# A heterogeneous graph attention layer over typed nodes and edges

A Trainium2 kernel in raw Bass, and a series of changes to it. Each change is traced through the code, then its result is given.

A node phase walks blocks of 1024 rows: the sync engine loads `x` into a ring of four `xa` slots, the vector and gpsimd engines form layer-norm statistics, the scalar engine normalises, and the tensor engine adds per-type terms in PSUM; rows with their type, scales and biases go to `table`, and a default result goes to `out`. An edge phase then walks chunks of 512 edges: gpsimd gathers source and destination rows from `table`, the tensor engine projects them, and the vector engine carries a running maximum and running sums along each destination with scans. The finished row of each run is scattered into `out`. Each engine has its own program, written with `steps`, which unrolls eight steps, loops in groups of four and unrolls the rest. Only named semaphores order the engines, raised through `then_inc` or `sem_inc` and awaited through `after` or `wait_ge`; in the two phases most counts grow with the block or chunk number.

## The inputs

The reference program's inputs, by name, type and shape:

~~~text
x: float32 [50000, 128]
src: int32 [25000]
dst: int32 [25000]
edge_type_4: int32 [25000]
node_type_3: int32 [50000]
L0_gnn_Wk: float32 [3, 128, 128]
L0_gnn_bk: float32 [3, 128]
L0_gnn_Wq: float32 [3, 128, 128]
L0_gnn_bq: float32 [3, 128]
L0_gnn_Wv: float32 [3, 128, 128]
L0_gnn_bv: float32 [3, 128]
L0_gnn_Wa: float32 [3, 128, 128]
L0_gnn_ba: float32 [3, 128]
L0_gnn_rel_pri: float32 [4, 8]
L0_gnn_rel_att: float32 [4, 8, 16, 16]
L0_gnn_rel_msg: float32 [4, 8, 16, 16]
L0_gnn_skip: float32 [3]
L0_gnn_ln_g: float32 [3, 128]
L0_gnn_ln_b: float32 [3, 128]
~~~

## The kernel

This version passes the check below.

~~~python
import math
import concourse.bass as bass
from concourse import mybir
from contextlib import ExitStack
F32 = mybir.dt.float32
BF16 = mybir.dt.bfloat16
I32 = mybir.dt.int32
ALU = mybir.AluOpType
ACT = mybir.ActivationFunctionType
P = 128
G = 4
W = P * G
LN_EPS = 1e-05
DEN_EPS = 1e-16
FAR = 1e30
SKIP_ROW = 1 << 16
TAB = 96
class Step:
    def __init__(self, first, ring, trip=0):
        self.first, self.ring, self.trip = first, ring, trip
        self.c = first + ring * trip
        self.slot = first % ring
        self.round = first // ring + trip
    def back(self, k):
        return Step(self.first - k, self.ring, self.trip)
def gnn_layer(nc, x, src, dst, etype, ntype, Wk, bk, Wq, bq, Wv, bv, Wa, ba,
              rel_pri, rel_att, rel_msg, skip, ln_g, ln_b, table, out):
    N, D = x.shape
    E = src.shape[0]
    T = Wk.shape[0]
    R, H, DK, _ = rel_att.shape
    ROW = table.shape[1]
    assert D == P and H * DK == D
    C_TYPE, C_RSTD, C_BIAS, C_RSTD_KEEP, C_BIAS_KEEP = range(D, D + 5)
    assert ROW >= D + 5
    NG = 2 * G
    NW = P * NG
    NB = -(-N // NW)
    NC = -(-E // W)
    NT = NC * G
    E_LAST = E - (NC - 1) * W
    LO = min(NT, P)
    HI = NT - LO
    FULL = E // P
    REST = E - FULL * P
    RING = 4
    ctx = ExitStack()
    with ctx:
        def sb(name, shape, dt=F32):
            return ctx.enter_context(nc.sbuf_tensor(name, shape, dt))
        sems = {}
        def sem(name):
            if name not in sems:
                sems[name] = ctx.enter_context(nc.semaphore(name))
            return sems[name]
        wk, wq, wv, wa = (sb(n, [P, T, D]) for n in ("wk", "wq", "wv", "wa"))
        att_w = sb("att_w", [P, R, D])
        msg_w = sb("msg_w", [P, R, D])
        pri = sb("pri", [P, R])
        ident = sb("ident", [P, P])
        ident16 = sb("ident16", [P, P], BF16)
        head_ones = sb("head_ones", [P, P])
        NTAB = 6
        tab = sb("tab", [TAB, NTAB, D])
        tab16 = sb("tab16", [TAB, NTAB, D], BF16)
        type_of_row = sb("type_of_row", [TAB, P])
        spread_type = sb("spread_type", [TAB, P], BF16)
        gate_row = sb("gate_row", [TAB, 3])
        gate = sb("gate", [P, 4, T])
        minus_half = sb("minus_half", [P, NG])
        one = sb("one", [P, 2])
        rows_i = sb("rows_i", [P, 2, 3, P], I32)
        cols_f = sb("cols_f", [P, 3, NT])
        last_of_run = sb("last_of_run", [P, NT])
        index = sb("index", [P, NC, 3, G], I32)
        arena = sb("arena", [P, NB * NG * TAB // 2])
        hot_n = arena[:].bitcast(BF16).rearrange("p (n t) -> p n t", t=TAB)
        carved = [0]
        def carve(n):
            k = carved[0]
            carved[0] += n
            assert carved[0] * W <= arena.shape[1]
            v = arena[:, k * W:(k + n) * W]
            return v if n == 1 else v.rearrange("p (n w) -> p n w", w=W)
        hsm, hdm = carve(T), carve(T)
        km, vm = carve(R), carve(R)
        gm = carve(T)
        qs, prod = carve(1), carve(1)
        from_left = carve(1)
        te, ce = carve(2), carve(2)
        pm = carve(1)
        den, lnd, inv0, nt1, nt2 = (carve(1) for _ in range(5))
        ag, ge, nme, yge = (carve(1) for _ in range(4))
        hd_keep = carve(1)
        rows = sb("rows", [P, RING * NG * ROW])
        xa = rows[:].rearrange("p (s g d) -> p s g d", s=RING, g=NG)
        xd = rows[:, 0:RING * G * ROW].rearrange("p (s g d) -> p s g d", s=RING, g=G)
        xs = rows[:, RING * G * ROW:(RING + 2) * G * ROW].rearrange("p (s g d) -> p s g d", s=2, g=G)
        done_rows = sb("done_rows", [P, 2 * NG * D])
        oa = done_rows[:].rearrange("p (s g d) -> p s g d", s=2, g=NG)
        oe = done_rows[:].rearrange("p (s g d) -> p s g d", s=RING, g=G)
        tab_r1, tab_r2 = (done_rows[0:TAB, k * NTAB * D:(k + 1) * NTAB * D].rearrange("p (n d) -> p n d", n=NTAB)
                          for k in range(2))
        nt_all = sb("nt_all", [P, NB * NG], I32)
        keep_n = sb("keep_n", [P, NB * NG])
        bst = sb("bst", [P, NG, 6])
        bst2 = sb("bst2", [P, NG, 6])
        mv1 = sb("mv1", [P, NG, 2])
        mv2 = sb("mv2", [P, NG, 2])
        sc1 = sb("sc1", [P, 2, NG])
        sc2 = sb("sc2", [P, 2, 4, NG])
        hc = sb("hc", [P, 2, NG, D])
        hot_t = sb("hot_t", [TAB, RING, 2, W], BF16)
        nm = sb("nm", [P, NG, D])
        yg = sb("yg", [P, G, D])
        rows_f = nm[:].rearrange("p g d -> p (g d)")[:, 0:6 * P].rearrange("p (a k e) -> p a k e", a=2, k=3)
        tab_hi, tab_mid = (hc[0:TAB, k].rearrange("p g d -> p (g d)")[:, 0:NTAB * D // 2].bitcast(BF16)
                           .rearrange("p (n d) -> p n d", n=NTAB) for k in range(2))
        tab_lo = yg[0:TAB].rearrange("p g d -> p (g d)")[:, 0:NTAB * D // 2].bitcast(BF16)\
            .rearrange("p (n d) -> p n d", n=NTAB)
        icur = sb("icur", [P, 2, 2, G], I32)
        scur = sb("scur", [P, RING, G], I32)
        hot_e = sb("hot_e", [P, 2, G, TAB], BF16)
        hs = sb("hs", [P, G, D])
        hd = sb("hd", [P, G, D])
        tyb_s = sb("tyb_s", [P, W], BF16)
        tyb_d = sb("tyb_d", [P, RING, W], BF16)
        etb = sb("etb", [P, 2, W], I32)
        dstb = sb("dstb", [P, 2, W + 1], I32)
        same = sb("same", [P, W])
        cut = sb("cut", [P, 2, W])
        top = sb("top", [P, W + 1])
        run = sb("run", [P, 2, W + 1])
        yge2 = sb("yge2", [P, 2, W])
        psum = [ctx.enter_context(nc.psum_tensor(f"bank{i}", [P, W], F32)) for i in range(8)]
        block = ctx.enter_context(nc.Block())
        def after(eng, name, value):
            if not isinstance(value, int) or value > 0:
                eng.wait_ge(sem(name), value)
        def hold(eng, name):
            eng.sem_inc(sem(name), 1)
        HEAD = 2 * RING
        def steps(eng, body, n, depth):
            trips = (n - 2 - HEAD) // RING
            for j in range(HEAD):
                body(Step(j, RING))
            with eng.Fori(0, trips) as i:
                for u in range(RING):
                    body(Step(HEAD + u, RING, i))
            for j in range(HEAD + trips * RING, n + depth):
                body(Step(j, RING))
        def node_steps(eng, body):
            steps(eng, body, NB, 2)
        def edge_steps(eng, body):
            steps(eng, body, NC, 3)
        def live(s, k, n):
            return not isinstance(s.c, int) or 0 <= s.c - k < n
        def flat(t):
            return t.rearrange("p g d -> p (g d)")
        TAB_A, TAB_G, TAB_B, TAB_K, TAB_V, TAB_Q = range(NTAB)
        @block.sync
        def _(sp):
            w = sem("weights_in")
            sp.wait_ge(sem("cleared"), 6)
            for k, (v, shift) in enumerate(((src, 0), (dst, 0), (dst, 1))):
                sp.dma_start(rows_i[0:LO, 0, k, :],
                             v[shift:shift + LO * P].rearrange("(t e) -> t e", e=P)).then_inc(sem("index_in"), 16)
                n = FULL - LO if REST or not shift else FULL - LO - 1
                sp.dma_start(rows_i[0:n, 1, k, :],
                             v[shift + LO * P:shift + (LO + n) * P].rearrange("(t e) -> t e", e=P))\
                    .then_inc(sem("index_in"), 16)
                tail = v[shift + (LO + n) * P:E]
                sp.dma_start(rows_i[n:n + 1, 1, k, 0:tail.shape[0]],
                             tail.rearrange("(t e) -> t e", t=1)).then_inc(sem("index_in"), 16)
            sp.dma_start(nt_all[:, (NB - 1) * NG:], ntype[N - NW:N].rearrange("(p j) -> p j", j=NG))\
                .then_inc(sem("types_in"), 16)
            sp.dma_start(nt_all[:, 0:(NB - 1) * NG].rearrange("p (b j) -> p b j", j=NG),
                         ntype[0:(NB - 1) * NW].rearrange("(b p j) -> p b j", p=P, j=NG)).then_inc(sem("types_in"), 16)
            def load_x(base, s):
                sp.dma_start(xa[:, s.slot, :, 0:D], x[bass.ds(base, NW), :].rearrange("(p j) d -> p j d", j=NG))\
                    .then_inc(sem(f"x_in{s.slot}"), 16)
            ahead = 2
            for b in range(ahead):
                load_x(b * NW, Step(b, RING))
            for dst_w, src_w in ((wk, Wk), (wq, Wq), (wv, Wv), (wa, Wa)):
                sp.dma_start(dst_w[:, :, :], src_w.rearrange("t i o -> i t o")).then_inc(w, 16)
            sp.dma_start(gate[:, 0, :], skip.rearrange("(a t) -> a t", a=1).to_broadcast([P, T])).then_inc(w, 16)
            for part in range(3):
                for k, v in enumerate((ba, ln_g, ln_b, bk, bv, bq)):
                    sp.dma_start(tab[32 * part:32 * part + T, k, :], v).then_inc(w, 16)
                sp.dma_start(gate_row[32 * part:32 * part + T, 0:1],
                             skip.rearrange("(t a) -> t a", a=1)).then_inc(w, 16)
            for h in range(H):
                hrows = slice(h * DK, (h + 1) * DK)
                sp.dma_start(att_w[hrows, :, hrows], rel_att[:, h].rearrange("r d f -> d r f")).then_inc(w, 16)
                sp.dma_start(msg_w[hrows, :, hrows], rel_msg[:, h].rearrange("r d f -> d r f")).then_inc(w, 16)
                sp.dma_start(pri[hrows, :],
                             rel_pri[:, h:h + 1].rearrange("r a -> a r").to_broadcast([DK, R]),
                             allow_slow_non_contiguous=True).then_inc(w, 16)
            def store(name, rows_out, sbuf, base, slot):
                sp.dma_start(rows_out[bass.ds(base, NW), :].rearrange("(p j) d -> p j d", j=NG), sbuf)\
                    .then_inc(sem(f"{name}{slot}"), 16)
            def node_body(s):
                if live(s, 0, NB):
                    after(sp, "n_sc1", s.c + 1)
                    after(sp, "n_type", s.c + 1)
                    last = isinstance(s.c, int) and s.c == NB - 1
                    if last:
                        q = s.back(1)
                        sp.wait_ge(sem(f"t_out{q.slot}"), 16 * (q.round + 1))
                    store("t_out", table, xa[:, s.slot], N - NW if last else s.c * NW, s.slot)
                if live(s, -ahead, NB):
                    f = s.back(-ahead)
                    after(sp, "n_xb", 2 * (f.c - RING + 1))
                    after(sp, f"t_out{f.slot}", 16 * f.round)
                    load_x(min(f.c * NW, N - NW) if isinstance(f.c, int) else f.c * NW, f)
                if live(s, 2, NB):
                    p = s.back(2)
                    after(sp, "n_out", 2 * (p.c + 1))
                    last = isinstance(p.c, int) and p.c == NB - 1
                    if last:
                        q = p.back(1)
                        sp.wait_ge(sem(f"o_out{q.slot % 2}"), 16 * len(range(q.slot % 2, q.c + 1, 2)))
                    store("o_out", out, oa[:, p.slot % 2], N - NW if last else p.c * NW, p.slot % 2)
            node_steps(sp, node_body)
            for slot in range(2):
                sp.wait_ge(sem(f"o_out{slot}"), 16 * len(range(slot, NB, 2)))
            for slot in range(RING):
                sp.wait_ge(sem(f"t_out{slot}"), 16 * len(range(slot, NB, RING)))
            sp.sem_inc(sem("nodes_stored"), 1)
            def edge_body(s):
                if not live(s, 0, NC):
                    return
                after(sp, "e_vm", s.c - 1)
                after(sp, "e_same", s.c - 1)
                at = s.slot % 2
                n = E_LAST if isinstance(s.c, int) and s.c == NC - 1 else W
                sp.dma_start(etb[:, at, 0:n],
                             etype[bass.ds(s.c * W, n)].rearrange("(a e) -> a e", a=1).to_broadcast([P, n]))\
                    .then_inc(sem(f"e_in{s.slot}"), 16)
                lead = 0 if isinstance(s.c, int) and s.c == 0 else 1
                if not lead:
                    sp.wait_ge(sem("dve_init"), 1)
                sp.dma_start(dstb[:, at, 1 - lead:n + 1],
                             dst[bass.ds(s.c * W - lead, n + lead)].rearrange("(a e) -> a e", a=1)
                             .to_broadcast([P, n + lead])).then_inc(sem(f"e_in{s.slot}"), 16)
            edge_steps(sp, edge_body)
        @block.gpsimd
        def _(pool):
            for t in (rows_i, tab, att_w, msg_w):
                pool.memset(t[:], 0 if t is not rows_i else -1).then_inc(sem("cleared"), 1)
            pool.memset(gate_row[:], 0.0).then_inc(sem("cleared"), 1)
            pool.memset(xa[:, :, :, D + 5:ROW], 0.0).then_inc(sem("cleared"), 1)
            pool.memset(minus_half[:], -0.5).then_inc(sem("const"), 1)
            pool.memset(one[:], 1.0).then_inc(sem("const"), 1)
            for t in (ident, ident16):
                pool.memset(t[:], 0.0).then_inc(sem("pool_prep"), 1)
            pool.memset(head_ones[:], 1.0).then_inc(sem("pool_prep"), 1)
            pool.wait_ge(sem("pool_prep"), 3)
            for t in (ident, ident16):
                pool.affine_select(out=t[:], in_=t[:], compare_op=ALU.not_equal, fill=1.0, base=0,
                                   pattern=[[-1, P]], channel_multiplier=1).then_inc(sem("const"), 1)
            ho = head_ones[:].rearrange("p (h d) -> p h d", d=DK)
            pool.affine_select(out=ho, in_=ho, compare_op=ALU.is_ge, fill=0.0, base=0,
                               pattern=[[-DK, H], [0, DK]], channel_multiplier=1).then_inc(sem("pool_prep"), 1)
            pool.wait_ge(sem("pool_prep"), 4)
            pool.affine_select(out=ho, in_=ho, compare_op=ALU.is_ge, fill=0.0, base=DK - 1,
                               pattern=[[DK, H], [0, DK]], channel_multiplier=-1).then_inc(sem("const"), 1)
            pool.iota(type_of_row[:], pattern=[[0, P]], base=0, channel_multiplier=1,
                      allow_small_or_imprecise_dtypes=True).then_inc(sem("const"), 1)
            def linker(name, base):
                k = [0]
                def link(ins):
                    k[0] += 1
                    ins.then_inc(sem(name), 1)
                    after(pool, name, base + k[0])
                    hold(pool, "pool_turns")
                return link
            def norm1(s):
                col = lambda c: xa[:, s.slot, :, c]
                keep = keep_n[:, bass.ds(s.c * NG, NG)]
                link = linker("pool_n1", 4 * s.c)
                link(pool.tensor_scalar(sc1[:, 0], mv1[:, :, 1], LN_EPS, None, ALU.add))
                link(pool.tensor_tensor(col(C_RSTD), sc1[:, 0], minus_half[:], ALU.pow))
                pool.tensor_tensor(col(C_RSTD_KEEP), col(C_RSTD), keep, ALU.mult)
                link(pool.tensor_tensor(sc1[:, 1], mv1[:, :, 0], col(C_RSTD), ALU.mult))
                link(pool.tensor_scalar(col(C_BIAS), sc1[:, 1], -1.0, None, ALU.mult))
                pool.tensor_tensor(col(C_BIAS_KEEP), col(C_BIAS), keep, ALU.mult).then_inc(sem("n_sc1"), 1)
            def norm2(s, n, mv, sc, link, done):
                link(pool.tensor_scalar(sc[:, 0, 0:n], mv[:, 0:n, 1], LN_EPS, None, ALU.add))
                link(pool.tensor_tensor(sc[:, 1, 0:n], sc[:, 0, 0:n], minus_half[:, 0:n], ALU.pow))
                link(pool.tensor_tensor(sc[:, 2, 0:n], mv[:, 0:n, 0], sc[:, 1, 0:n], ALU.mult))
                pool.tensor_scalar(sc[:, 3, 0:n], sc[:, 2, 0:n], -1.0, None, ALU.mult).then_inc(sem(done), 1)
            pool.wait_ge(sem("keep_ready"), 1)
            def node_body(s):
                if live(s, 0, NB):
                    after(pool, "n_mv1", s.c + 1)
                    hold(pool, "pool_turns")
                    norm1(s)
                if live(s, 1, NB):
                    p = s.back(1)
                    after(pool, "n_mv2", p.c + 1)
                    hold(pool, "pool_turns")
                    norm2(p, NG, mv2, sc2[:, p.slot % 2], linker("pool_n2", 3 * p.c), "n_sc2")
            node_steps(pool, node_body)
            pool.wait_ge(sem("index_ready"), 3)
            def gathers(s, k):
                for g in range(G):
                    pool.indirect_dma_start(
                        out=xd[:, s.slot, g, :] if k else xs[:, s.slot % 2, g, :], out_offset=None, in_=table,
                        in_offset=bass.IndirectOffsetOnAxis(ap=icur[:, s.slot % 2, k, g:g + 1], axis=0))\
                        .then_inc(sem(f"g_{'sd'[k]}{s.slot}"), 16)
            def gather_indices(s):
                chunk = index[:, s.c, 0:2, :] if isinstance(s.c, int) else \
                    index[:, bass.ds(s.c, 1), 0:2, :].rearrange("p a k g -> p (a k) g")
                if not isinstance(s.c, int) or s.c >= 2:
                    q = s.back(2)
                    for k in "sd":
                        after(pool, f"g_{k}{q.slot}", 16 * G * (q.round + 1))
                    hold(pool, "pool_turns")
                pool.tensor_copy(icur[:, s.slot % 2], chunk).then_inc(sem("icur_ready"), 1)
                after(pool, "icur_ready", s.c + 1)
                hold(pool, "pool_turns")
            pool.wait_ge(sem("nodes_stored"), 1)
            gather_indices(Step(0, RING))
            gathers(Step(0, RING), 0)
            gathers(Step(0, RING), 1)
            def edge_body(s):
                n = s.back(-1)
                if live(s, 3, NC):
                    p = s.back(3)
                    after(pool, "e_mv2", p.c + 1)
                    hold(pool, "pool_turns")
                    norm2(p, G, mv2, sc2[:, p.slot % 2], linker("pool_e2", 3 * p.c), "e_sc2")
                if live(s, -1, NC):
                    gather_indices(n)
                    after(pool, "e_turned", n.c - 1)
                    hold(pool, "pool_turns")
                    gathers(n, 0)
                if live(s, 3, NC):
                    after(pool, f"scattered{p.slot}", 16 * G * p.round)
                    after(pool, "e_y2", p.c + 1)
                    hold(pool, "pool_turns")
                    pool.tensor_tensor(oe[:, p.slot], xd[:, p.slot, :, 0:D],
                                       yge2[:, p.slot % 2].rearrange("p (g d) -> p g d", g=G), ALU.add)\
                        .then_inc(sem("e_out"), 1)
                    pool.tensor_copy(scur[:, p.slot], index[:, p.c, 2, :] if isinstance(p.c, int) else
                                     index[:, bass.ds(p.c, 1), 2, :].rearrange("p a g -> p (a g)"))\
                        .then_inc(sem("scur_ready"), 1)
                    after(pool, "e_out", p.c + 1)
                    after(pool, "scur_ready", p.c + 1)
                    hold(pool, "pool_turns")
                if live(s, -1, NC):
                    gathers(n, 1)
                if live(s, 3, NC):
                    for g in range(G):
                        pool.indirect_dma_start(
                            out=out, out_offset=bass.IndirectOffsetOnAxis(ap=scur[:, p.slot, g:g + 1], axis=0),
                            in_=oe[:, p.slot, g, :], in_offset=None, bounds_check=N - 1, oob_is_err=False)\
                            .then_inc(sem(f"scattered{p.slot}"), 16)
            edge_steps(pool, edge_body)
            for slot in range(RING):
                pool.wait_ge(sem(f"scattered{slot}"), 16 * G * len(range(slot, NC, RING)))
        @block.scalar
        def _(act):
            act.wait_ge(sem("weights_in"), W_LOADS)
            act.activation(gate[:, 1, :], gate[:, 0, :], ACT.Exp, scale=-1.0).then_inc(sem("gate_exp"), 1)
            act.activation(gate_row[:, 1:2], gate_row[:, 0:1], ACT.Exp, scale=-1.0).then_inc(sem("gate_exp"), 1)
            def node_body(s):
                if live(s, 0, NB):
                    after(act, f"x_in{s.slot}", 16 * (s.round + 1))
                    after(act, "n_sc1", s.c + 1)
                    after(act, "n_res", 2 * (s.c - 1))
                    for g in range(NG):
                        row = xa[:, s.slot, g]
                        ins = act.activation(hc[:, s.slot % 2, g], row[:, 0:D], ACT.Relu,
                                             bias=row[:, C_BIAS_KEEP:C_BIAS_KEEP + 1],
                                             scale=row[:, C_RSTD_KEEP:C_RSTD_KEEP + 1])
                    ins.then_inc(sem("n_hc"), 1)
                    after(act, "n_hot_ps", s.c + 1)
                    act.activation(hot_t[:, s.slot], psum[6][0:TAB, :].bitcast(BF16).rearrange("p (k e) -> p k e", k=2),
                                   ACT.Copy).then_inc(sem("n_hot"), 1)
                if live(s, 1, NB):
                    p = s.back(1)
                    after(act, "n_sc2", p.c + 1)
                    after(act, "n_res", 2 * (p.c + 1))
                    after(act, "n_y", 2 * p.c)
                    for g in range(NG):
                        ins = act.activation(nm[:, g], psum[g // G][:, g % G * P:(g % G + 1) * P], ACT.Identity,
                                             bias=sc2[:, p.slot % 2, 3, g:g + 1], scale=sc2[:, p.slot % 2, 1, g:g + 1])
                    ins.then_inc(sem("n_nm"), 1)
            node_steps(act, node_body)
            def edge_body(s):
                c, b, a, z = s, s.back(1), s.back(2), s.back(3)
                act.activation(one[:, 1:2], one[:, 0:1], ACT.Ln)
                if live(s, 0, NC):
                    after(act, f"g_s{c.slot}", 16 * G * (c.round + 1))
                    after(act, f"g_d{c.slot}", 16 * G * (c.round + 1))
                    after(act, "e_turned", c.c)
                    for g in range(G):
                        for to, row in ((hs, xs[:, c.slot % 2, g]), (hd, xd[:, c.slot, g])):
                            ins = act.activation(to[:, g], row[:, 0:D], ACT.Relu, bias=row[:, C_BIAS:C_BIAS + 1],
                                                 scale=row[:, C_RSTD:C_RSTD + 1])
                    ins.then_inc(sem("e_h"), 1)
                if live(s, 2, NC):
                    after(act, "e_te", a.c + 1)
                    act.activation(flat(ce), flat(te), ACT.Exp).then_inc(sem("e_ce"), 1)
                if live(s, 0, NC):
                    after(act, "e_turned", c.c + 1)
                    act.activation(hot_t[:, c.slot], psum[2][0:TAB, :].bitcast(BF16).rearrange("p (k e) -> p k e", k=2),
                                   ACT.Copy).then_inc(sem("e_hot"), 1)
                if live(s, 3, NC):
                    after(act, "e_sc2", z.c + 1)
                    after(act, "e_res", z.c + 1)
                    for g in range(G):
                        ins = act.activation(nme[:, g * D:(g + 1) * D], psum[6][:, g * P:(g + 1) * P], ACT.Identity,
                                             bias=sc2[:, z.slot % 2, 3, g:g + 1], scale=sc2[:, z.slot % 2, 1, g:g + 1])
                    ins.then_inc(sem("e_nm"), 1)
                if live(s, 1, NC):
                    after(act, "e_q", b.c + 1)
                    act.activation(qs, psum[5][:], ACT.Copy).then_inc(sem("e_qs"), 1)
                    after(act, "e_same", b.c + 1)
                    act.activation(cut[:, b.slot % 2], same[:], ACT.Copy, bias=-FAR, scale=FAR).then_inc(sem("e_cut"), 1)
                if live(s, 2, NC):
                    after(act, "e_den", a.c + 1)
                    act.activation(lnd, den, ACT.Ln).then_inc(sem("e_lnd"), 1)
                    after(act, "e_lnd", a.c + 1)
                    act.activation(inv0, lnd, ACT.Exp, scale=-1.0).then_inc(sem("e_inv0"), 1)
                if live(s, 0, NC):
                    after(act, "e_spread", 2 * (c.c + 1))
                    act.activation(tyb_s[:], psum[2][:], ACT.Copy).then_inc(sem("e_tyb"), 1)
                    act.activation(tyb_d[:, c.slot], psum[5][:], ACT.Copy).then_inc(sem("e_tyb"), 1)
                if live(s, 2, NC):
                    after(act, "e_ag", a.c + 1)
                    act.activation(ge, ag, ACT.Gelu).then_inc(sem("e_ge"), 1)
                    after(act, "e_res", a.c)
                    for g in range(G):
                        row = xd[:, a.slot, g]
                        ins = act.activation(hd_keep[:, g * D:(g + 1) * D], row[:, 0:D], ACT.Relu,
                                             bias=row[:, C_BIAS_KEEP:C_BIAS_KEEP + 1],
                                             scale=row[:, C_RSTD_KEEP:C_RSTD_KEEP + 1])
                    ins.then_inc(sem("e_hc"), 1)
            edge_steps(act, edge_body)
        @block.tensor
        def _(pe):
            pe.wait_ge(sem("const"), 6)
            pe.wait_ge(sem("rows_ready"), 1)
            for k in range(3):
                pe.transpose(psum[k][:, 0:LO], rows_f[0:LO, 0, k, :], ident[0:LO, 0:LO])
                pe.transpose(psum[k][:, LO:NT], rows_f[0:HI, 1, k, :], ident[0:HI, 0:HI])\
                    .then_inc(sem("cols_ps"), 1)
            pe.wait_ge(sem("tables_ready"), 1)
            pe.wait_ge(sem("index_ready"), 3)
            pe.wait_ge(sem("hot_n_ready"), 1)
            def by_type(ps, hot, tab_row, start, stop):
                for g in range(G):
                    ins = pe.matmul(ps[:, g * P:(g + 1) * P], hot[:, g * P:(g + 1) * P], tab16[:, tab_row, :],
                                    start=start, stop=stop, skip_group_check=True)
                return ins
            def node_body(s):
                if live(s, 1, NB):
                    p = s.back(1)
                    after(pe, "n_hc", p.c + 1)
                    after(pe, "n_hot", p.c + 1)
                    after(pe, "n_nm", p.c)
                    for h in range(2):
                        pe.matmul(psum[h][:], ident[:], flat(hc[:, p.slot % 2, h * G:(h + 1) * G]),
                                  start=True, stop=False, skip_group_check=True)
                        by_type(psum[h], hot_t[:, p.slot, h], TAB_A, False, True).then_inc(sem("n_res"), 1)
                if live(s, 2, NB):
                    p = s.back(2)
                    for h in range(2):
                        after(pe, "n_y", 2 * p.c - 1 + h)
                        by_type(psum[2 + h], hot_t[:, p.slot, h], TAB_G, True, True).then_inc(sem("n_g"), 1)
                        after(pe, "n_out", 2 * p.c - 1 + h)
                        pe.matmul(psum[4 + h][:], ident[:], xa[:, p.slot, h * G:(h + 1) * G, 0:D],
                                  start=True, stop=False, skip_group_check=True)
                        by_type(psum[4 + h], hot_t[:, p.slot, h], TAB_B, False, True).then_inc(sem("n_xb"), 1)
                if live(s, 0, NB):
                    after(pe, "n_hot", s.c)
                    ps = psum[6][0:TAB, :].bitcast(BF16)
                    for g in range(NG):
                        ins = pe.transpose(ps[:, g * P:(g + 1) * P],
                                           hot_n[:, bass.ds(s.c * NG + g, 1), :].rearrange("p a t -> p (a t)"),
                                           ident16[:])
                    ins.then_inc(sem("n_hot_ps"), 1)
            node_steps(pe, node_body)
            pe.wait_ge(sem("n_out"), 2 * NB)
            def project(ps, weights, tab_row, rows_m, hot, s):
                for t in range(T):
                    pe.matmul(ps[:], weights[:, t], rows_m[:, t], start=(t == 0), stop=False)
                return pe.matmul(ps[:], tab16[:, tab_row, :], hot, start=False, stop=True)
            def edge_body(s):
                c, b, a, z = s, s.back(1), s.back(2), s.back(3)
                if live(s, 3, NC):
                    after(pe, "e_y", z.c)
                    by_type(psum[7], hot_t[:, z.slot, 1], TAB_G, True, True).then_inc(sem("e_g"), 1)
                if live(s, 1, NC):
                    after(pe, "e_hsm", b.c + 1)
                    after(pe, "e_prod", b.c)
                    project(psum[3], wk, TAB_K, hsm, hot_t[:, b.slot, 0], b).then_inc(sem("e_k"), 1)
                if live(s, 0, NC):
                    after(pe, "e_h", c.c + 1)
                    after(pe, "e_hsm", c.c)
                    after(pe, "e_hdm", c.c)
                    for g in range(G):
                        pe.transpose(psum[0][:, g * P:(g + 1) * P], hs[:, g], ident[:])
                        pe.transpose(psum[1][:, g * P:(g + 1) * P], hd[:, g], ident[:])
                    after(pe, "e_hot16", 2 * (c.c + 1))
                    after(pe, "e_tyb", 2 * c.c)
                    for k in range(2):
                        for g in range(G):
                            ins = pe.transpose(psum[2][0:TAB, :].bitcast(BF16)[:, k * W + g * P:k * W + (g + 1) * P],
                                               hot_e[:, k, g, :], ident16[:])
                    ins.then_inc(sem("e_turned"), 1)
                if live(s, 1, NC):
                    after(pe, "e_hdm", b.c + 1)
                    after(pe, "e_te", b.c)
                    project(psum[5], wq, TAB_Q, hdm, hot_t[:, b.slot, 1], b).then_inc(sem("e_q"), 1)
                if live(s, 0, NC):
                    after(pe, "e_hot", c.c + 1)
                    pe.matmul(psum[2][:], spread_type[:], hot_t[:, c.slot, 0], start=True, stop=True)\
                        .then_inc(sem("e_spread"), 1)
                if live(s, 1, NC):
                    after(pe, "e_pm", b.c)
                    project(psum[4], wv, TAB_V, hsm, hot_t[:, b.slot, 0], b).then_inc(sem("e_v"), 1)
                if live(s, 3, NC):
                    after(pe, "e_nm", z.c + 1)
                    by_type(psum[6], hot_t[:, z.slot, 1], TAB_B, True, True).then_inc(sem("e_b"), 1)
                if live(s, 0, NC):
                    after(pe, "e_qs", c.c)
                    pe.matmul(psum[5][:], spread_type[:], hot_t[:, c.slot, 1], start=True, stop=True)\
                        .then_inc(sem("e_spread"), 1)
                if live(s, 1, NC):
                    after(pe, "e_km", b.c + 1)
                    for r in range(R):
                        ins = pe.matmul(psum[3][:], att_w[:, r], km[:, r], start=(r == 0), stop=(r == R - 1))
                    ins.then_inc(sem("e_rot"), 1)
                    after(pe, "e_vm", b.c + 1)
                    for r in range(R):
                        ins = pe.matmul(psum[4][:], msg_w[:, r], vm[:, r], start=(r == 0), stop=(r == R - 1))
                    ins.then_inc(sem("e_msg"), 1)
                    after(pe, "e_prod", b.c + 1)
                    after(pe, "e_tyb", 2 * (min(b.c + 2, NC) if isinstance(b.c, int) else b.c + 2))
                    pe.matmul(psum[5][:], head_ones[:], prod, start=True, stop=True).then_inc(sem("e_att"), 1)
                if live(s, 2, NC):
                    after(pe, "e_hc", a.c + 1)
                    after(pe, "e_y2", a.c)
                    pe.matmul(psum[6][:], ident[:], hd_keep, start=True, stop=False, skip_group_check=True)
                    after(pe, "e_gm", a.c + 1)
                    for t in range(T):
                        for g in range(G):
                            pe.matmul(psum[6][:, g * P:(g + 1) * P], gm[:, t, g * P:(g + 1) * P], wa[:, t],
                                      start=False, stop=False, skip_group_check=True)
                    by_type(psum[6], hot_t[:, a.slot, 1], TAB_A, False, True).then_inc(sem("e_res"), 1)
            edge_steps(pe, edge_body)
        @block.vector
        def _(dve):
            chain = [0]
            def link(ins):
                chain[0] += 1
                ins.then_inc(sem("dve_prep"), 1)
                dve.wait_ge(sem("dve_prep"), chain[0])
            dve.memset(top[:, W:W + 1], 0.0)
            dve.memset(run[:, :, W:W + 1], 0.0)
            dve.memset(hot_e[:].rearrange("p k g t -> p (k g t)").bitcast(F32), 0.0)
            dve.memset(dstb[:, 0, 0:1], -1).then_inc(sem("dve_init"), 1)
            link(dve.memset(arena[:], 0.0))
            dve.wait_ge(sem("index_in"), 16 * 9)
            dve.tensor_copy(rows_f, rows_i[:]).then_inc(sem("rows_ready"), 1)
            def one_hot(hot, types, n):
                v = hot.rearrange("p n (k c) -> p n k c", c=32)
                for t in range(T):
                    ins = dve.tensor_scalar(v[:, :, :, t], types.unsqueeze(2).to_broadcast([P, n, 3]),
                                            float(t), None, ALU.is_equal)
                return ins
            dve.wait_ge(sem("types_in"), 32)
            one_hot(hot_n, nt_all[:], NB * NG).then_inc(sem("hot_n_ready"), 1)
            dve.wait_ge(sem("cols_ps"), 3)
            for k in range(3):
                last = dve.tensor_copy(cols_f[:, k, :], psum[k][:, 0:NT])
            link(last)
            for k in range(2):
                dve.tensor_scalar(index[:, :, k, :], cols_f[:, k, :].rearrange("p (c g) -> p c g", g=G),
                                  0.0, None, ALU.max).then_inc(sem("index_ready"), 1)
            link(dve.tensor_tensor(last_of_run[:], cols_f[:, 1, :], cols_f[:, 2, :], ALU.is_equal))
            dve.scalar_tensor_tensor(index[:, :, 2, :], last_of_run[:].rearrange("p (c g) -> p c g", g=G),
                                     float(SKIP_ROW), cols_f[:, 1, :].rearrange("p (c g) -> p c g", g=G),
                                     ALU.mult, ALU.add).then_inc(sem("index_ready"), 1)
            dve.wait_ge(sem("gate_exp"), 2)
            link(dve.tensor_scalar(gate[:, 1, :], gate[:, 1, :], 1.0, None, ALU.add))
            link(dve.reciprocal(gate[:, 2, :], gate[:, 1, :]))
            link(dve.tensor_scalar(gate[:, 3, :], gate[:, 2, :], -1.0, 1.0, ALU.mult, ALU.add))
            link(dve.tensor_scalar(gate_row[:, 1:2], gate_row[:, 1:2], 1.0, None, ALU.add))
            link(dve.reciprocal(gate_row[:, 2:3], gate_row[:, 1:2]))
            v = hot_n.rearrange("p n (k c) -> p n k c", c=32)
            dve.wait_ge(sem("hot_n_ready"), 1)
            link(dve.tensor_scalar(keep_n[:], v[:, :, 0, 0], gate[:, 3, 0:1], None, ALU.mult))
            link(dve.scalar_tensor_tensor(keep_n[:], v[:, :, 0, 1], gate[:, 3, 1:2], keep_n[:], ALU.mult, ALU.add))
            dve.scalar_tensor_tensor(keep_n[:], v[:, :, 0, 2], gate[:, 3, 2:3], keep_n[:], ALU.mult, ALU.add)\
                .then_inc(sem("keep_ready"), 1)
            dve.wait_ge(sem("weights_in"), W_LOADS)
            dve.wait_ge(sem("cols_ps"), 3)
            link(dve.tensor_scalar(tab[:, TAB_A, :], tab[:, TAB_A, :], gate_row[:, 2:3], None, ALU.mult))
            link(dve.tensor_copy(tab_hi, tab[:]))
            link(dve.tensor_tensor(tab_r1, tab[:], tab_hi, ALU.subtract))
            link(dve.tensor_copy(tab_mid, tab_r1))
            link(dve.tensor_tensor(tab_r2, tab_r1, tab_mid, ALU.subtract))
            link(dve.tensor_copy(tab_lo, tab_r2))
            for part, t in enumerate((tab_hi, tab_mid, tab_lo)):
                part_rows = slice(32 * part, 32 * part + 32)
                dve.tensor_copy(tab16[part_rows], t[part_rows])
            dve.wait_ge(sem("const"), 6)
            dve.scalar_tensor_tensor(spread_type[:], type_of_row[:], float(T - 1), type_of_row[:],
                                     ALU.is_le, ALU.mult)
            for r in range(R):
                dve.tensor_scalar(att_w[:, r], att_w[:, r], pri[:, r:r + 1], 1.0 / math.sqrt(DK),
                                  ALU.mult, ALU.mult)
            for t in range(T):
                ins = dve.tensor_scalar(wa[:, t], wa[:, t], gate[:, 2, t:t + 1], None, ALU.mult)
            ins.then_inc(sem("tables_ready"), 1)
            dve.wait_ge(sem("tables_ready"), 1)
            def stats(rows_of, n, b, mv, name, count):
                for g in range(n):
                    ins = dve.bn_stats(b[:, g], rows_of(g))
                ins.then_inc(sem(name + "_parts"), 1)
                after(dve, name + "_parts", count + 1)
                hold(dve, "dve_turns")
                for g in range(n):
                    ins = dve.bn_aggr(mv[:, g], b[:, g])
                ins.then_inc(sem(name), 1)
            def node_body(s):
                if live(s, 0, NB):
                    after(dve, f"x_in{s.slot}", 16 * (s.round + 1))
                    after(dve, "n_sc1", s.c)
                    dve.tensor_copy(xa[:, s.slot, :, C_TYPE], nt_all[:, bass.ds(s.c * NG, NG)]).then_inc(sem("n_type"), 1)
                    stats(lambda g: xa[:, s.slot, g, 0:D], NG, bst, mv1, "n_mv1", s.c)
                if live(s, 1, NB):
                    p = s.back(1)
                    after(dve, "n_res", 2 * (p.c + 1))
                    after(dve, "n_sc2", p.c)
                    stats(lambda g: psum[g // G][:, g % G * P:(g % G + 1) * P], NG, bst2, mv2, "n_mv2", p.c)
                if live(s, 2, NB):
                    p = s.back(2)
                    after(dve, "n_nm", p.c + 1)
                    after(dve, f"o_out{p.slot % 2}", 16 * (2 * p.round + p.slot // 2))
                    for h in range(2):
                        after(dve, "n_g", 2 * p.c + h + 1)
                        after(dve, "n_out", 2 * p.c + h)
                        dve.tensor_tensor(flat(yg[:]), flat(nm[:, h * G:(h + 1) * G]), psum[2 + h][:], ALU.mult)\
                            .then_inc(sem("n_y"), 1)
                        after(dve, "n_y", 2 * p.c + h + 1)
                        after(dve, "n_xb", 2 * p.c + h + 1)
                        dve.tensor_tensor(flat(oa[:, p.slot % 2, h * G:(h + 1) * G]), flat(yg[:]), psum[4 + h][:],
                                          ALU.add).then_inc(sem("n_out"), 1)
            node_steps(dve, node_body)
            def mask(out_ap, types, value, rows_in):
                return dve.scalar_tensor_tensor(out_ap, types, float(value), rows_in, ALU.is_equal, ALU.mult)
            def edge_body(s):
                c, b, a, z = s, s.back(1), s.back(2), s.back(3)
                if live(s, 2, NC):
                    dve.tensor_copy(top[:, 0:1], top[:, W:W + 1]).then_inc(sem("e_top0"), 1)
                    after(dve, "e_top0", a.c + 1)
                    after(dve, "e_cut", a.c + 1)
                    after(dve, "e_att", a.c + 1)
                    at = a.slot % 2
                    dve.tensor_tensor_scan(top[:, 1:W + 1], cut[:, at], psum[5][:], top[:, 0:1],
                                           ALU.add, ALU.max).then_inc(sem("e_top"), 1)
                    after(dve, "e_top", a.c + 1)
                    dve.tensor_tensor(from_left, top[:, 0:W], cut[:, at], ALU.add).then_inc(sem("e_left"), 1)
                    dve.tensor_tensor(te[:, 1], psum[5][:], top[:, 1:W + 1], ALU.subtract)
                    after(dve, "e_left", a.c + 1)
                    dve.tensor_tensor(te[:, 0], from_left, top[:, 1:W + 1], ALU.subtract).then_inc(sem("e_te"), 1)
                if live(s, 0, NC):
                    after(dve, f"g_s{c.slot}", 16 * G * (c.round + 1))
                    after(dve, f"g_d{c.slot}", 16 * G * (c.round + 1))
                    for k, r in enumerate((xs[:, c.slot % 2], xd[:, c.slot])):
                        one_hot(hot_e[:, k], r[:, :, C_TYPE], G).then_inc(sem("e_hot16"), 1)
                if live(s, 3, NC):
                    after(dve, "e_res", z.c + 1)
                    stats(lambda g: psum[6][:, g * P:(g + 1) * P], G, bst2, mv2, "e_mv2", z.c)
                if live(s, 1, NC):
                    after(dve, f"e_in{b.slot}", 32 * (b.round + 1))
                    after(dve, "e_cut", b.c)
                    dve.tensor_tensor(same[:], dstb[:, b.slot % 2, 1:W + 1], dstb[:, b.slot % 2, 0:W],
                                      ALU.is_equal).then_inc(sem("e_same"), 1)
                    after(dve, "e_k", b.c + 1)
                    for r in range(R):
                        ins = mask(km[:, r], etb[:, b.slot % 2], r, psum[3][:])
                    ins.then_inc(sem("e_km"), 1)
                if live(s, 2, NC):
                    dve.tensor_copy(run[:, :, 0:1], run[:, :, W:W + 1]).then_inc(sem("e_run0"), 1)
                    after(dve, "e_ce", a.c + 1)
                    after(dve, "e_msg", a.c + 1)
                    dve.tensor_tensor(pm, psum[4][:], ce[:, 1], ALU.mult).then_inc(sem("e_pm"), 1)
                    after(dve, "e_run0", a.c + 1)
                    dve.tensor_tensor_scan(run[:, 1, 1:W + 1], ce[:, 0], ce[:, 1], run[:, 1, 0:1],
                                           ALU.mult, ALU.add).then_inc(sem("e_wsum"), 1)
                    after(dve, "e_wsum", a.c + 1)
                    dve.tensor_scalar(den, run[:, 1, 1:W + 1], DEN_EPS, None, ALU.add).then_inc(sem("e_den"), 1)
                    after(dve, "e_pm", a.c + 1)
                    dve.tensor_tensor_scan(run[:, 0, 1:W + 1], ce[:, 0], pm, run[:, 0, 0:1],
                                           ALU.mult, ALU.add).then_inc(sem("e_run"), 1)
                if live(s, 3, NC):
                    after(dve, "e_nm", z.c + 1)
                    after(dve, "e_g", z.c + 1)
                    dve.tensor_tensor(yge, nme, psum[7][:], ALU.mult).then_inc(sem("e_y"), 1)
                    after(dve, "e_y", z.c + 1)
                    after(dve, "e_b", z.c + 1)
                    after(dve, "e_out", z.c - 1)
                    dve.tensor_tensor(yge2[:, z.slot % 2], yge, psum[6][:], ALU.add).then_inc(sem("e_y2"), 1)
                if live(s, 2, NC):
                    after(dve, "e_inv0", a.c + 1)
                    dve.tensor_tensor(nt1, den, inv0, ALU.mult).then_inc(sem("e_nt"), 1)
                    after(dve, "e_nt", 2 * a.c + 1)
                    dve.scalar_tensor_tensor(nt2, nt1, 2.0, inv0, ALU.subtract, ALU.mult).then_inc(sem("e_nt"), 1)
                    after(dve, "e_nt", 2 * a.c + 2)
                    after(dve, "e_run", a.c + 1)
                    dve.scalar_tensor_tensor(ag, nt2, -1.0, run[:, 0, 1:W + 1], ALU.mult, ALU.mult)\
                        .then_inc(sem("e_ag"), 1)
                if live(s, 1, NC):
                    after(dve, "e_v", b.c + 1)
                    for r in range(R):
                        ins = mask(vm[:, r], etb[:, b.slot % 2], r, psum[4][:])
                    ins.then_inc(sem("e_vm"), 1)
                if live(s, 0, NC):
                    after(dve, "e_turned", c.c + 1)
                    after(dve, "e_tyb", 2 * (c.c + 1))
                    after(dve, "e_q", c.c)
                    for t in range(T):
                        ins = mask(hdm[:, t], tyb_d[:, c.slot], t, psum[1][:])
                    ins.then_inc(sem("e_hdm"), 1)
                if live(s, 1, NC):
                    after(dve, "e_rot", b.c + 1)
                    after(dve, "e_qs", b.c + 1)
                    dve.tensor_tensor(prod, psum[3][:], qs, ALU.mult).then_inc(sem("e_prod"), 1)
                if live(s, 2, NC):
                    after(dve, "e_ge", a.c + 1)
                    for t in range(T):
                        ins = mask(gm[:, t], tyb_d[:, a.slot], t, ge)
                    ins.then_inc(sem("e_gm"), 1)
                if live(s, 0, NC):
                    after(dve, "e_v", c.c)
                    for t in range(T):
                        ins = mask(hsm[:, t], tyb_s[:], t, psum[0][:])
                    ins.then_inc(sem("e_hsm"), 1)
            edge_steps(dve, edge_body)
TABLE_ROW = 136
W_LOADS = 16 * (4 + 1 + 3 * 7 + 3 * 8)
_INS = ["x", "src", "dst", "edge_type_4", "node_type_3"] + [
    "L0_gnn_" + n for n in ("Wk", "bk", "Wq", "bq", "Wv", "bv", "Wa", "ba", "rel_pri", "rel_att",
                            "rel_msg", "skip", "ln_g", "ln_b")]
def kernel(**inputs):
    import numpy as np
    import concourse.bacc as bacc
    from concourse.bass_utils import run_bass_kernel_spmd
    nc = bacc.Bacc("TRN2", target_bir_lowering=False, num_devices=1)
    arrays, args = {}, []
    for name in _INS:
        a = np.ascontiguousarray(inputs[name])
        arrays["in_" + name] = a
        args.append(nc.dram_tensor("in_" + name, a.shape, mybir.dt.from_np(a.dtype), kind="ExternalInput").ap())
    shape = inputs["x"].shape
    args.append(nc.dram_tensor("out_x", shape, F32, kind="ExternalOutput").ap())
    table = nc.dram_tensor("node_table", (shape[0], TABLE_ROW), F32, kind="Internal").ap()
    gnn_layer(nc, *args[:-1], table, args[-1])
    r = run_bass_kernel_spmd(nc, [arrays], core_ids=[0])
    return r.results[0]["out_x"]
~~~

## The check

Each version is built for the chip and then run in the instruction-level simulator with its race detector on. The run must end, and the outputs must be finite and agree with the reference within bounds. A version can fail by a data race (a PSUM bank conflict among them), a semaphore race, a deadlock, NaN or inf, wrong values, a read of memory that it has not written, or a refusal by the build. The simulator fills memory that was never written with NaN and refuses most reads of bytes that still belong to an earlier tile.

## Change 1, to the kernel above

~~~diff
--- before.py
+++ after.py
@@ -371,12 +371,13 @@
                     after(act, f"x_in{s.slot}", 16 * (s.round + 1))
                     after(act, "n_sc1", s.c + 1)
                     after(act, "n_res", 2 * (s.c - 1))
-                    for g in range(NG):
-                        row = xa[:, s.slot, g]
-                        ins = act.activation(hc[:, s.slot % 2, g], row[:, 0:D], ACT.Relu,
-                                             bias=row[:, C_BIAS_KEEP:C_BIAS_KEEP + 1],
-                                             scale=row[:, C_RSTD_KEEP:C_RSTD_KEEP + 1])
-                    ins.then_inc(sem("n_hc"), 1)
+                    for h in range(2):
+                        for g in range(h * G, (h + 1) * G):
+                            row = xa[:, s.slot, g]
+                            ins = act.activation(hc[:, s.slot % 2, g], row[:, 0:D], ACT.Relu,
+                                                 bias=row[:, C_BIAS_KEEP:C_BIAS_KEEP + 1],
+                                                 scale=row[:, C_RSTD_KEEP:C_RSTD_KEEP + 1])
+                        ins.then_inc(sem("n_hc"), 1)
                     after(act, "n_hot_ps", s.c + 1)
                     act.activation(hot_t[:, s.slot], psum[6][0:TAB, :].bitcast(BF16).rearrange("p (k e) -> p k e", k=2),
                                    ACT.Copy).then_inc(sem("n_hot"), 1)
~~~

The change splits the scalar engine's loop over the node block's `hc` groups into two halves and increments `n_hc` after each half, so twice per block. Two things are to be checked: whether the tensor engine's waits `n_hc` at `p.c + 1` and `n_hot` at `p.c + 1` together cover both halves of `hc`, and whether each `hc` slot is rewritten only after the matmuls that read it.

`n_hc` now rises by 2 per block, so for block 0 `after(pe, "n_hc", p.c + 1)` passes at 1, when only groups 0 to 3 of `hc` are written. The next line is `after(pe, "n_hot", p.c + 1)`. `n_hot` rises once per block, on the `hot_t` activation, which the scalar engine queues behind all eight `hc` activations of that block. The Trainium skill, page "PSUM — Partial Sum Buffer", states that ScalarE's queue is strict FIFO. `n_hot` therefore covers both halves, and both waits stand before the first residual matmul. The `n_hc` wait only became easier to meet, so it cannot block.

Block `c` writes the slot that block `c - 2` used. Its activations wait for `n_res` at `2 * (s.c - 1)`. `n_res` rises once per half, so for block 2 the wait is 2, which means both halves of block 0. Each increment sits on the last `by_type` matmul, behind the identity matmul that reads `hc`, and matmuls complete in program order. No matmul still reads the slot when it is rewritten.

Verdict: it passes the check.

Result: the version passed the check.

## Change 2, on top of change 1

~~~diff
--- before.py
+++ after.py
@@ -161,7 +161,7 @@
         @block.sync
         def _(sp):
             w = sem("weights_in")
-            sp.wait_ge(sem("cleared"), 6)
+            sp.wait_ge(sem("cleared"), 5)
             for k, (v, shift) in enumerate(((src, 0), (dst, 0), (dst, 1))):
                 sp.dma_start(rows_i[0:LO, 0, k, :],
                              v[shift:shift + LO * P].rearrange("(t e) -> t e", e=P)).then_inc(sem("index_in"), 16)
@@ -621,8 +621,10 @@
                 ins = dve.tensor_scalar(wa[:, t], wa[:, t], gate[:, 2, t:t + 1], None, ALU.mult)
             ins.then_inc(sem("tables_ready"), 1)
             dve.wait_ge(sem("tables_ready"), 1)
-            def stats(rows_of, n, b, mv, name, count):
+            def stats(rows_of, n, b, mv, name, count, ready=None):
                 for g in range(n):
+                    if ready:
+                        ready(g)
                     ins = dve.bn_stats(b[:, g], rows_of(g))
                 ins.then_inc(sem(name + "_parts"), 1)
                 after(dve, name + "_parts", count + 1)
~~~

The change lowers the sync engine's wait on `cleared` from 6 to 5 and gives `stats` an optional `ready` callback that no caller passes. Two things are to be checked: whether five increments of `cleared` cover every buffer that the following loads write, and whether the memset of `xa[:, :, :, D + 5:ROW]` is ordered before `store` reads those columns.

Gpsimd raises `cleared` after the memsets of `rows_i`, `tab`, `att_w`, `msg_w` and `gate_row`, in that order, and a sixth time after `xa[:, :, :, D + 5:ROW]`. The Trainium skill's "GPSIMD Engine Reference" says that each core starts an instruction after its share of the one before, and that an instruction completes when all eight cores are done. A count of 5 therefore means the first five memsets. The loads behind the wait write those five buffers, buffers that gpsimd does not clear, and `xa[:, s.slot, :, 0:D]`. That last target is columns 0 to 127, while the sixth memset writes columns 133 to 135, so they share no byte.

`store` reads all 136 columns, and it follows `after(sp, "n_sc1", s.c + 1)`. `n_sc1` rises on the last gpsimd instruction of `norm1`, which every core reaches after its share of the sixth memset. The padding of all four slots is therefore in place at the first store, and no node-phase instruction writes it again. The new `ready` argument stays `None` and adds no instruction.

Verdict: it passes the check.

Result: the version passed the check.

## Change 3, to the kernel above

~~~diff
--- before.py
+++ after.py
@@ -116,7 +116,7 @@
         rows_f = nm[:].rearrange("p g d -> p (g d)")[:, 0:6 * P].rearrange("p (a k e) -> p a k e", a=2, k=3)
         tab_hi, tab_mid = (hc[0:TAB, k].rearrange("p g d -> p (g d)")[:, 0:NTAB * D // 2].bitcast(BF16)
                            .rearrange("p (n d) -> p n d", n=NTAB) for k in range(2))
-        tab_lo = yg[0:TAB].rearrange("p g d -> p (g d)")[:, 0:NTAB * D // 2].bitcast(BF16)\
+        tab_lo = nm[0:TAB].rearrange("p g d -> p (g d)")[:, 0:NTAB * D // 2].bitcast(BF16)\
             .rearrange("p (n d) -> p n d", n=NTAB)
         icur = sb("icur", [P, 2, 2, G], I32)
         scur = sb("scur", [P, RING, G], I32)
~~~

The change places `tab_lo` in the storage of `nm`, which also holds `rows_f`, instead of in `yg`. Two things are to be checked: whether the tensor engine's transposes have finished reading `rows_f` before the vector engine writes `tab_lo`, and whether the copy of `tab_lo` into `tab16` is complete before the scalar engine first writes `nm` in the node phase.

`rows_f` takes words 0 to 767 of each partition of `nm`, and `tab_lo` takes words 0 to 383 of partitions 0 to 95, so the two share bytes. The tensor engine reads `rows_f` in six transposes, two for each `k`, and raises `cols_ps` on the second of each two. The Trainium skill's page on TensorE states that matmuls, of which a transpose is a mode, complete in program order. `cols_ps` at 3 therefore ends all six reads. The vector engine passes `dve.wait_ge(sem("cols_ps"), 3)` before its work on `tab`, and writes `tab_lo` at the end of that work.

`link` makes that write complete before the loop that copies the three parts reads it. The copy into rows 64 to 95 of `tab16` precedes the scaling of `wa`, whose last instruction raises `tables_ready`, on the vector engine's strict FIFO queue. The tensor engine waits for `tables_ready` before any node matmul. The first activation into `nm` waits for `n_res` at 2, which only those matmuls raise, so `tab_lo` has been consumed by then.

Verdict: it passes the check.

Result: the version passed the check.

## Change 4, on top of change 2

~~~diff
--- before.py
+++ after.py
@@ -112,11 +112,10 @@
         hc = sb("hc", [P, 2, NG, D])
         hot_t = sb("hot_t", [TAB, RING, 2, W], BF16)
         nm = sb("nm", [P, NG, D])
-        yg = sb("yg", [P, G, D])
         rows_f = nm[:].rearrange("p g d -> p (g d)")[:, 0:6 * P].rearrange("p (a k e) -> p a k e", a=2, k=3)
         tab_hi, tab_mid = (hc[0:TAB, k].rearrange("p g d -> p (g d)")[:, 0:NTAB * D // 2].bitcast(BF16)
                            .rearrange("p (n d) -> p n d", n=NTAB) for k in range(2))
-        tab_lo = yg[0:TAB].rearrange("p g d -> p (g d)")[:, 0:NTAB * D // 2].bitcast(BF16)\
+        tab_lo = nm[0:TAB].rearrange("p g d -> p (g d)")[:, 0:NTAB * D // 2].bitcast(BF16)\
             .rearrange("p (n d) -> p n d", n=NTAB)
         icur = sb("icur", [P, 2, 2, G], I32)
         scur = sb("scur", [P, RING, G], I32)
@@ -133,6 +132,7 @@
         run = sb("run", [P, 2, W + 1])
         yge2 = sb("yge2", [P, 2, W])
         psum = [ctx.enter_context(nc.psum_tensor(f"bank{i}", [P, W], F32)) for i in range(8)]
+        RES_BANKS = ((psum[0], psum[1]), (psum[4], psum[5]))
         block = ctx.enter_context(nc.Block())
         def after(eng, name, value):
             if not isinstance(value, int) or value > 0:
@@ -161,7 +161,7 @@
         @block.sync
         def _(sp):
             w = sem("weights_in")
-            sp.wait_ge(sem("cleared"), 5)
+            sp.wait_ge(sem("cleared"), 6)
             for k, (v, shift) in enumerate(((src, 0), (dst, 0), (dst, 1))):
                 sp.dma_start(rows_i[0:LO, 0, k, :],
                              v[shift:shift + LO * P].rearrange("(t e) -> t e", e=P)).then_inc(sem("index_in"), 16)
@@ -385,9 +385,10 @@
                     p = s.back(1)
                     after(act, "n_sc2", p.c + 1)
                     after(act, "n_res", 2 * (p.c + 1))
-                    after(act, "n_y", 2 * p.c)
+                    after(act, "n_out", 2 * p.c)
+                    res = RES_BANKS[p.slot % 2]
                     for g in range(NG):
-                        ins = act.activation(nm[:, g], psum[g // G][:, g % G * P:(g % G + 1) * P], ACT.Identity,
+                        ins = act.activation(nm[:, g], res[g // G][:, g % G * P:(g % G + 1) * P], ACT.Identity,
                                              bias=sc2[:, p.slot % 2, 3, g:g + 1], scale=sc2[:, p.slot % 2, 1, g:g + 1])
                     ins.then_inc(sem("n_nm"), 1)
             node_steps(act, node_body)
@@ -640,21 +641,22 @@
                     stats(lambda g: xa[:, s.slot, g, 0:D], NG, bst, mv1, "n_mv1", s.c)
                 if live(s, 1, NB):
                     p = s.back(1)
-                    after(dve, "n_res", 2 * (p.c + 1))
                     after(dve, "n_sc2", p.c)
-                    stats(lambda g: psum[g // G][:, g % G * P:(g % G + 1) * P], NG, bst2, mv2, "n_mv2", p.c)
+                    res = RES_BANKS[p.slot % 2]
+                    stats(lambda g: res[g // G][:, g % G * P:(g % G + 1) * P], NG, bst2, mv2, "n_mv2", p.c,
+                          lambda g: after(dve, "n_res", 2 * p.c + g // G + 1) if g % G == 0 else None)
                 if live(s, 2, NB):
                     p = s.back(2)
                     after(dve, "n_nm", p.c + 1)
-                    after(dve, f"o_out{p.slot % 2}", 16 * (2 * p.round + p.slot // 2))
+                    halves = [flat(nm[:, h * G:(h + 1) * G]) for h in range(2)]
                     for h in range(2):
                         after(dve, "n_g", 2 * p.c + h + 1)
-                        after(dve, "n_out", 2 * p.c + h)
-                        dve.tensor_tensor(flat(yg[:]), flat(nm[:, h * G:(h + 1) * G]), psum[2 + h][:], ALU.mult)\
-                            .then_inc(sem("n_y"), 1)
+                        dve.tensor_tensor(halves[h], halves[h], psum[2 + h][:], ALU.mult).then_inc(sem("n_y"), 1)
+                    after(dve, f"o_out{p.slot % 2}", 16 * (2 * p.round + p.slot // 2))
+                    for h, bank in enumerate((7, 2)):
                         after(dve, "n_y", 2 * p.c + h + 1)
                         after(dve, "n_xb", 2 * p.c + h + 1)
-                        dve.tensor_tensor(flat(oa[:, p.slot % 2, h * G:(h + 1) * G]), flat(yg[:]), psum[4 + h][:],
+                        dve.tensor_tensor(flat(oa[:, p.slot % 2, h * G:(h + 1) * G]), halves[h], psum[bank][:],
                                           ALU.add).then_inc(sem("n_out"), 1)
             node_steps(dve, node_body)
             def mask(out_ap, types, value, rows_in):
~~~

The change removes `yg`, moves `tab_lo` into `nm`, and has the scalar and vector engines read residuals through `RES_BANKS` and final sums from `psum[7]` and `psum[2]`. Two things are to be checked: whether the tensor engine's `node_body` writes each block's residual into the pair `RES_BANKS[p.slot % 2]`, and whether `psum[7]` and `psum[2]` hold the `TAB_B` sums when the vector engine adds them.

The tensor engine's `node_body` is untouched: it writes the residual with `pe.matmul(psum[h][:], ...)`, banks 0 and 1 for every block. The readers take `RES_BANKS[p.slot % 2]`, which is banks 0 and 1 for block 0 and banks 4 and 5 for block 1. In step 2 the vector engine waits for `n_res` at 3 and then runs `bn_stats` on `psum[4]`. The third increment says only that half 0 of block 1 stands in `psum[0]`.

Up to that increment the setup has written banks 0 to 2, and the node steps banks 0, 1 and 6. In step 2 the tensor engine reaches `psum[4]` only after both residual halves of block 1 and the `TAB_G` product of half 0 of block 0. The wait is therefore met while bank 4 is unwritten, and `n_sc1` at 2 and `n_sc2` at 1, which the vector engine also waits for in step 2, have risen by then. A later read would find `TAB_B` sums there.

The `TAB_B` sums still go to banks 4 and 5, so `psum[7]` is never filled in the node phase and `psum[2]` holds `TAB_G`. That second fault comes later, because step 2 runs the statistics of block 1 before the sums of block 0.

Verdict: it reads memory that it has not written, or goes out of bounds.

Result: the version read memory that it had not written, or went out of bounds.

~~~text
RuntimeError: Attempt to read data for psum tensor bank4 (id: 5) accessed memory that's uninitialized
~~~

## Change 5, to the kernel above

~~~diff
--- before.py
+++ after.py
@@ -161,7 +161,7 @@
         @block.sync
         def _(sp):
             w = sem("weights_in")
-            sp.wait_ge(sem("cleared"), 6)
+            sp.wait_ge(sem("cleared"), 5)
             for k, (v, shift) in enumerate(((src, 0), (dst, 0), (dst, 1))):
                 sp.dma_start(rows_i[0:LO, 0, k, :],
                              v[shift:shift + LO * P].rearrange("(t e) -> t e", e=P)).then_inc(sem("index_in"), 16)
@@ -250,7 +250,6 @@
             for t in (rows_i, tab, att_w, msg_w):
                 pool.memset(t[:], 0 if t is not rows_i else -1).then_inc(sem("cleared"), 1)
             pool.memset(gate_row[:], 0.0).then_inc(sem("cleared"), 1)
-            pool.memset(xa[:, :, :, D + 5:ROW], 0.0).then_inc(sem("cleared"), 1)
             pool.memset(minus_half[:], -0.5).then_inc(sem("const"), 1)
             pool.memset(one[:], 1.0).then_inc(sem("const"), 1)
             for t in (ident, ident16):
~~~

The change deletes the memset of `xa[:, :, :, D + 5:ROW]` and lowers the sync engine's wait on `cleared` from 6 to 5. Two things are to be checked: whether the five remaining increments of `cleared` cover every buffer that the following loads write, and whether every column of `xa[:, s.slot]` has been written when `store` sends the row to `table`.

Five memsets still raise `cleared`: `rows_i`, `tab`, `att_w`, `msg_w` and `gate_row`. The loads behind the wait either write one of these five or write buffers that gpsimd does not clear, such as `nt_all`, `wk` and `xa[:, s.slot, :, 0:D]`. A count of 5 therefore covers every cleared buffer that the loads write, and the wait can be met.

`D` is 128 and `TABLE_ROW` is 136. In a slot of `xa`, `load_x` writes columns 0 to 127, the vector engine writes `C_TYPE`, column 128, and `norm1` writes `C_RSTD` to `C_BIAS_KEEP`, columns 129 to 132. Columns 133 to 135 now have no writer before the edge phase. In step 0 the sync engine waits for `n_sc1` and `n_type` at 1 and then calls `store("t_out", table, xa[:, s.slot], ...)`, whose source spans all 136 columns. This first store reads three columns per row of `rows` that were never written.

Only the check's rule is broken: after the gathers the edge phase uses columns 0 to 132, so a chip would carry unused bytes through `table`.

Verdict: it reads memory that it has not written, or goes out of bounds.

Result: the version read memory that it had not written, or went out of bounds.

~~~text
RuntimeError: Attempt to read data for sbuf tensor rows (id: 29) accessed memory that's partially uninitialized
~~~
